# A change to a kernel

A Trainium2 kernel in Tile. Each change is traced through the code before it is run; then its result is given, and at the end why.

## The inputs

The reference program's inputs, by name, type and shape:

~~~text
L0_attn_a_x: float32 [4, 512, 128]
L0_attn_a_W: float32 [400, 128]
L0_attn_b_Wi: float32 [128, 128]
L0_attn_b_Wf: float32 [128, 128]
L0_attn_b_Wg: float32 [128, 128]
L0_attn_b_conv_i: float32 [128, 4]
L0_attn_b_conv_f: float32 [128, 4]
L0_attn_b_g_norm_weight: float32 [128]
L0_attn_b_Wo: float32 [128, 128]
L0_ffn_gate_w: float32 [8, 128]
L0_ffn_expert_bias: float32 [8]
L0_ffn_w1: float32 [8, 128, 352]
L0_ffn_w2: float32 [8, 352, 128]
L0_ffn_w3: float32 [8, 128, 352]
~~~

## The kernel

This version passes the check below. Parts that the changes do not touch are left out, as marked.

~~~python
from contextlib import ExitStack
import concourse.bass as bass
import concourse.tile as tile
from concourse import mybir
from concourse.masks import make_identity
from concourse._compat import with_exitstack
FP = mybir.dt.float32
BF = mybir.dt.bfloat16
I32 = mybir.dt.int32
AF = mybir.ActivationFunctionType
ALU = mybir.AluOpType
AX = mybir.AxisListType
PSUM = bass.MemoryType.PSUM
P = 128
LN_EPS = 1e-5
ATT_EPS = 1e-7
RMS_EPS = 1e-5
NEG = -1.0e30
LOW = -3.0e38
ET = mybir.EngineType
@with_exitstack
def kernel_body(
# ... lines 23 to 39 left out
):
    nc = tc.nc
    B, T, C = x.shape
    NB = T // P
    NH = W.shape[0] - 3 * C
    HS = C // NH
    HV = HS + 1
    NG = NH // 4
    NE, _, HID = w1.shape
    CK = conv_i.shape[1]
    FCH = [(f, min(P, HID - f)) for f in range(0, HID, P)]
    f0l = FCH[-1][0]
    HT = B // 2 * NB
    NS = (2 * HT * P + NE * (P - 1)) // P
    NJ = (NS + 1) // 2 * 2
    NR = 2 * HT * P
    CW = C + 2
    assert T == 4 * P and C == P and HS == 8 and len(FCH) == 3
    const = ctx.enter_context(tc.tile_pool(name="const", bufs=1))
    resid = ctx.enter_context(tc.tile_pool(name="resid", bufs=B))
    lnp = ctx.enter_context(tc.tile_pool(name="ln", bufs=1))
    rp = ctx.enter_context(tc.tile_pool(name="route", bufs=1))
    ps_r = ctx.enter_context(tc.tile_pool(name="ps_r", bufs=3, space=PSUM))
    ps_1 = ctx.enter_context(tc.tile_pool(name="ps_1", bufs=1, space=PSUM))
    wnat = const.tile([P, 4, C], FP, tag="wnat", name="wnat")
    xs = []
    for b in range(B):
        xb = resid.tile([P, NB, C], FP, tag="x", name=f"x0_{b}")
# ... lines 68 to 74 left out
    gnat = const.tile([NE, C], FP, tag="gnat", name="gnat")
    bias8 = const.tile([P, NE], FP, tag="bias8", name="bias8")
    w13 = const.tile([P, NE, 2, HID], FP, tag="w13", name="w13")
    w2s = const.tile([P, NE, len(FCH), C], FP, tag="w2s", name="w2s")
    hw = const.tile([P, 4, C], FP, tag="hw", name="hw")
    cw = const.tile([P, 2, CK], FP, tag="cw", name="cw")
    gn = const.tile([P, 1], FP, tag="gn", name="gn")
    zero = const.tile([P, C], FP, tag="zero", name="zero")
    spare_rows = const.tile([P, NS, 2], I32, tag="spare_rows", name="spare_rows")
    halves = [(gen, q) for gen in (1, 2) for q in range(2)]
# ... lines 85 to 102 left out
    def clear(h):
        places = xg[h][nrow[h] :].rearrange("(n p) c -> p n c", p=P)
        nc.sync.dma_start(
            out=places[:, :, 0:C], in_=zero.unsqueeze(1).to_broadcast([P, NS, C])
        )
        nc.sync.dma_start(out=places[:, :, C:CW].bitcast(I32), in_=spare_rows)
    ident = const.tile([P, P], FP, tag="ident", name="ident")
    make_identity(nc, ident)
    ones = const.tile([P, P], FP, tag="ones", name="ones")
    nc.gpsimd.memset(ones, 1.0)
    upto = const.tile([P, P], FP, tag="upto", name="upto")
# ... lines 114 to 117 left out
    after = const.tile([P, P], FP, tag="after", name="after")
# ... lines 119 to 122 left out
    negm = const.tile([P, P], FP, tag="negm", name="negm")
    negm4 = const.tile([P, 4, P], BF, tag="negm4", name="negm4")
    identb = const.tile([P, P], BF, tag="identb", name="identb")
    nc.vector.tensor_copy(identb, ident)
    mhalf = const.tile([P, 1], FP, tag="mhalf", name="mhalf")
    nc.vector.memset(mhalf, -0.5)
    aeps = const.tile([P, 1], FP, tag="aeps", name="aeps")
    nc.vector.memset(aeps, ATT_EPS)
    upto_b = const.tile([P, P], BF, tag="upto_b", name="upto_b")
    nc.vector.tensor_tensor(upto_b, upto, ident, ALU.subtract)
    mone = const.tile([P, 1], FP, tag="mone", name="mone")
    nc.vector.memset(mone, -1.0)
    ones_b = const.tile([P, P], BF, tag="ones_b", name="ones_b")
    nc.gpsimd.memset(ones_b, 1.0)
    kidx = const.tile([P, HT], FP, tag="kidx", name="kidx")
    jidx = const.tile([P, NJ], FP, tag="jidx", name="jidx")
    jrow = const.tile([P, NS], FP, tag="jrow", name="jrow")
    unused = const.tile([P, NS], FP, tag="unused", name="unused")
    away = const.tile([P, 2 * HT, NS], BF, tag="away", name="away")
    sidx = const.tile([P, P], FP, tag="sidx", name="sidx")
    pidx = const.tile([P, 1], FP, tag="pidx", name="pidx")
# ... lines 144 to 149 left out
    ):
        nc.gpsimd.iota(
            t, pattern=pattern, base=base, channel_multiplier=by,
            allow_small_or_imprecise_dtypes=True,
        )
    nc.gpsimd.iota(
        kidx, pattern=[[P, HT]], base=0, channel_multiplier=0,
        allow_small_or_imprecise_dtypes=True,
    )
    nc.gpsimd.iota(
        jidx, pattern=[[1, NJ]], base=0, channel_multiplier=0,
        allow_small_or_imprecise_dtypes=True,
    )
    nc.gpsimd.memset(w2s[HID - f0l :, :, len(FCH) - 1, :], 0.0)
    rows = const.tile([P, 2 * HT], I32, tag="rows", name="rows")
    nc.gpsimd.iota(
        rows.rearrange("p (i n) -> p i n", n=NB), pattern=[[T, 4], [1, NB]],
        base=0, channel_multiplier=NB,
    )
# ... lines 169 to 171 left out
    dummy = const.tile([P, 1], FP, tag="dummy", name="dummy")
    def numbered(pool, q):
        xks[q] = [pool.tile([P, HT, CW], FP, tag=f"xk{k}{q}", name=f"xk{k}{q}") for k in range(2)]
        for k in range(2):
            nc.gpsimd.tensor_copy(
                xks[q][k][:, :, C].bitcast(I32), rows[:, k * HT : (k + 1) * HT]
            )
    numbered(const, 0)
    eidx = const.tile([P, NE], FP, tag="eidx", name="eidx")
    for e in range(NE):
        nc.gpsimd.memset(eidx[:, e : e + 1], float(e - NE))
    END = object()
    def ring(nm):
        return ps_r.tile([P, 2, T], FP, tag="r", name=nm)
    def run(stream):
        for _ in stream:
            pass
    def chain(*streams):
        for s in streams:
            yield from s
    def both(*streams):
        streams = list(streams)
        while streams:
            streams = [s for s in streams if next(s, END) is not END]
            yield
    def skip(n):
        for _ in range(n):
            yield
    def normed(xb, dst, nm, wait=0):
        st = lnp.tile([P, NB, nc.vector.BN_STATS_DIM], FP, tag="st", name=f"st_{nm}", bufs=2)
        mv = lnp.tile([P, NB, nc.vector.BN_AGGR_DIM], FP, tag="mv", name=f"mv_{nm}", bufs=2)
        for n in range(NB):
            nc.vector.bn_stats(st[:, n, :], xb[:, n, :])
        for n in range(NB):
            nc.vector.bn_aggr(mv[:, n, :], st[:, n, :])
        rs = lnp.tile([P, NB], FP, tag="rs", name=f"rs_{nm}", bufs=2)
        nc.gpsimd.tensor_scalar(rs, mv[:, :, 1], LN_EPS, None, ALU.add)
        nc.gpsimd.tensor_tensor(rs, rs, mhalf[:, 0:1].to_broadcast([P, NB]), ALU.pow)
        yield from skip(1 + wait)
        for n in range(NB):
            nc.vector.tensor_scalar(
                dst[:, n, :], xb[:, n, :], mv[:, n, 0:1], rs[:, n : n + 1],
                ALU.subtract, ALU.mult,
            )
        yield
    def turned(dst, xn, nm):
        ps = ring(f"ps_{nm}")[:, 0, :]
        for n in range(NB):
            nc.tensor.transpose(ps[:, n * P : (n + 1) * P], xn[:, n, :], ident)
        nc.scalar.copy(dst, ps)
    def busy(ps, n):
        for _ in range(n):
            nc.tensor.matmul(
                ps, ident, ident.unsqueeze(1).to_broadcast([P, ps.shape[1] // P, P]),
                start=True, stop=True,
            )
    gT = const.tile([P, NE], FP, tag="gT", name="gT")
    hsel = const.tile([P, NG], FP, tag="hsel", name="hsel")
    wT = const.tile([P, 4, P], FP, tag="wT", name="wT")
    wfk = const.tile([P, CK, C], FP, tag="wfk", name="wfk")
    def weights():
        pw = ring("pw")
        p4 = pw[:, 0, :].rearrange("p (k c) -> p k c", k=4)
        for k in range(3):
            nc.tensor.transpose(p4[:, k, :], wnat[:, k, :], ident)
        nc.tensor.transpose(p4[:, 3, :NH], wnat[:NH, 3, :], ident[:NH, :NH])
        nc.scalar.copy(wT[:, 0:3, :], p4[:, 0:3, :])
        nc.scalar.copy(wT[:, 3, :NH], p4[:, 3, :NH])
        nc.vector.tensor_reduce(
            hsel, ident.rearrange("p (j g d) -> p g j d", g=NG, d=HS), AX.XY, ALU.add
        )
    def later_weights():
        pw = ring("pw2")
        nc.tensor.transpose(pw[:, 0, 0:NE], gnat, ident[:NE, :NE])
        nc.vector.tensor_copy(gT, pw[:, 0, 0:NE])
        dg = rp.tile([P, CK, C], FP, tag="xn", name="dg")
        nc.vector.tensor_scalar(gn, gn, -0.5, None, ALU.mult)
        nc.gpsimd.tensor_tensor(
            dg, ident.unsqueeze(1).to_broadcast([P, CK, C]),
            cw[:, 1, :].unsqueeze(2).to_broadcast([P, CK, C]), ALU.mult,
        )
        yield
        pc = ring("pc")[:, 0, :]
        nc.tensor.matmul(pc, ones, dg, start=True, stop=True)
        nc.vector.tensor_tensor(
            wfk, pc.rearrange("p (k c) -> p k c", k=CK),
# ... lines 258 to 260 left out
    def attention(first_half_done):
        ctx_a = ExitStack()
        ap1 = ctx_a.enter_context(tc.tile_pool(name="a1", bufs=1))
        ap2 = ctx_a.enter_context(tc.tile_pool(name="a2", bufs=2))
        od = ps_1.tile([P, T], FP, tag="od", name="od")
        oo = ps_1.tile([P, T], FP, tag="oo", name="oo")
        spare, oo = oo[:, (NB - 1) * P :], oo[:, 0 : (NB - 1) * P]
        gst = []
        for k in range(2):
            gs = ap1.tile([P, 4, T], BF, tag=f"gs{k}", name=f"gs{k}")
            gt = ap1.tile([P, 4, T], BF, tag=f"gt{k}", name=f"gt{k}")
            gst.append((gs, gt))
        def clear_gst(k, eng):
            for t, w in zip(gst[k], (1.0019378662109375, -1.0058441162109375)):
                eng.memset(t.rearrange("p j t -> p (j t)").bitcast(FP), w)
        clear_gst(0, nc.vector)
        pairs = [(i, j) for j in range(NB - 1) for i in range(j + 1, NB)]
        NF = NB - 1
        made = {}
        def gates(b):
            xn = ap1.tile([P, NB, C], FP, tag="xn", name=f"xn_a{b}")
            yield from normed(xs[b], xn, f"a{b}")
            if b == 1:
                clear_gst(1, nc.gpsimd)
            xnT = ap1.tile([P, T], FP, tag="xnT", name=f"xnT_{b}")
            turned(xnT, xn, f"a{b}")
            yield
            pr = ring(f"pr_{b}").rearrange("p k (n c) -> p (k n) c", c=2 * P)
            vg = wT.rearrange("p k c -> p (k c)")[:, 2 * P : 3 * P + NH]
            for n in range(NB):
                nc.tensor.matmul(
                    pr[:, n, 0 : C + NH], xnT[:, n * P : (n + 1) * P], vg, start=True, stop=True
                )
            r = pr[:, :, C : C + NH]
            lq = ap1.tile([P, NB * NH], FP, tag="lq", name=f"lq_{b}")
            rneg = ap1.tile([P, NB * NH], FP, tag="rneg", name=f"rneg_{b}")
            lq3, rneg3 = (t.rearrange("p (n h) -> p n h", n=NB) for t in (lq, rneg))
            nc.vector.tensor_scalar(lq3, r, 0.0, None, ALU.min)
            nc.vector.scalar_tensor_tensor(rneg3, lq3, 2.0, r, ALU.mult, ALU.subtract)
            nc.scalar.activation(rneg, rneg, AF.Exp)
            nc.scalar.activation(rneg, rneg, AF.Ln, bias=ones[:, 0:1])
            v = ap2.tile([P, NB, NH, HV], FP, tag="v", name=f"v_{b}", bufs=3)
# ... lines 303 to 306 left out
            yield
            nc.vector.tensor_tensor(lq, lq, rneg, ALU.subtract)
            pp = ring(f"pqk_{b}")
            for w in range(2):
                nc.tensor.matmul(pp[:, w, :], wT[:, w, :], xnT, start=True, stop=True)
            qT = ap2.tile([P, T], FP, tag="qT", name=f"qT_{b}", bufs=3)
            nc.scalar.copy(qT, pp[:, 0, :])
            yield
            kf = ap2.tile([P, T], FP, tag="kf", name=f"kf_{b}", bufs=3)
            nc.vector.tensor_copy(kf, pp[:, 1, :])
            yield
            pg = ring(f"pG_{b}")
            n0, n1, n2 = NB * NH, NF * NH, (NF - 1) * NH
            pe = pg[:, 0, 0 : n0 + n1 + n2]
            nc.tensor.matmul(pe[:, 0:n0], upto, lq, start=True, stop=True)
            nc.tensor.matmul(pe[:, n0 : n0 + n1], after, lq[:, 0:n1], start=True, stop=True)
            nc.tensor.matmul(pe[:, n0 + n1 :], ones, lq[:, NH : NH + n2], start=True, stop=True)
            if b == 0:
                busy(ring("busy_3")[:, 0, :], 2)
            G3 = ap1.tile([P, 3, NB * NH], BF, tag="G3", name=f"G3_{b}")
            rest = ap1.tile([P, NB * NH], FP, tag="rest", name=f"rest_{b}")
            nc.vector.tensor_copy(
                G3[:, 0, :].rearrange("p (g j n) -> p g j n", g=NG, n=NB),
                pe[:, 0:n0].rearrange("p (n j g) -> p g j n", n=NB, g=NG),
            )
            nc.vector.tensor_tensor(
                rest.rearrange("p (g j n) -> p g j n", g=NG, n=NB),
                pe[:, 0:n0].rearrange("p (n j g) -> p g j n", n=NB, g=NG),
                G3[:, 0, :].rearrange("p (g j n) -> p g j n", g=NG, n=NB), ALU.subtract,
            )
            nc.vector.tensor_copy(G3[:, 1, :], rest)
            nc.vector.tensor_tensor(G3[:, 2, :], rest, G3[:, 1, :], ALU.subtract)
            ab = ap2.tile([P, NF * NH + n1 + n2], FP, tag="ab", name=f"ab_{b}", bufs=3)
            nc.scalar.activation(ab, pe[:, NH:], AF.Exp)
            yield
            pt3 = ring(f"pg3_{b}")[0 : NB * NH, 0, 0 : 3 * P].rearrange("p (r t) -> p r t", r=3)
            for k in range(3):
                nc.tensor.matmul(pt3[:, k, :], G3[:, k, :], identb, start=True, stop=True)
            if b == 0:
                busy(ring("busy_4")[:, 0, :], 1)
            GT = ap1.tile([NB * NH, 3, P], BF, tag="GT", name=f"GT_{b}")
            nc.scalar.copy(GT, pt3)
            gd = tc.dram_tile([NB * NH, 3, P], BF, name=f"gd_{b}")
            nc.sync.dma_start(out=gd, in_=GT)
            gs, gt = gst[b % 2]
            other = nc.scalar if b == 0 else nc.sync
            for g in range(NG):
                rows = gd[4 * NB * g : 4 * NB * (g + 1)].rearrange("m r t -> r m t")
                for r0, dst, dma in ((0, gs, nc.sync), (3, gt, other)):
                    dma.dma_start(
                        out=dst[32 * g + r0 : 32 * g + r0 + 3].rearrange(
                            "p j (n t) -> p (j n) t", t=P
                        ),
                        in_=rows,
                    )
            yb = ap2.tile([P, NB, NH, HV], FP, tag="yb", name=f"yb_{b}", bufs=3)
            o = ap2.tile([P, len(pairs), NH, HV], FP, tag="vo", name=f"vo_{b}", bufs=3)
            a3 = ab.rearrange("p (k h) -> p k h", h=NH)
            made[b] = (qT, kf, v, o, a3, yb)
            yield
            for k, (i, j) in enumerate(pairs):
                if i == j + 1:
                    src, by = v[:, j, :, :], NF + j
                else:
                    src, by = o[:, k - 1, :, :], 2 * NF + i - 2
                nc.gpsimd.tensor_tensor(
                    o[:, k, :, :], src, a3[:, by, :].unsqueeze(2).to_broadcast([P, NH, HV]),
                    ALU.mult,
                )
                if k % 2:
                    yield
        def absolute(dst, src):
            nc.vector.tensor_scalar(
                dst.bitcast(I32), src.bitcast(I32), 0x7FFFFFFF, None, ALU.bitwise_and
            )
        ROUND = (
# ... lines 383 to 386 left out
        AT = {(t, 0): (0, t * P) for t in range(NB)}
        AT.update({(1, 1): (1, 0), (2, 1): (1, P), (3, 1): (1, 2 * P), (3, 3): (1, 3 * P)})
        AT.update({(2, 2): (2, 0), (3, 2): (2, P)})
        def keys(b, g):
            kT = ap2.tile([P, T], FP, tag="kT", name=f"kT_{b}_{g}")
            nc.gpsimd.tensor_scalar(kT, made[b][1], hsel[:, g : g + 1], None, ALU.mult)
            return kT
        def decay(b, g, half, dec):
            gs, gt = gst[b % 2]
            pd = ring(f"pd_{b}_{g}_{half}")
            for k in range(2):
                i = 2 * half + k
                nc.tensor.matmul(pd[:, k, :], identb, negm4, start=True, stop=False)
                for hh in range(4):
                    r, t = slice(32 * g, 32 * g + 6), slice(i * P, (i + 1) * P)
                    nc.tensor.matmul(
                        pd[:, k, hh * P : (hh + 1) * P], gs[r, hh, t], gt[r, hh, t],
                        start=False, stop=(hh == 3),
                    )
            nc.scalar.activation(
                dec[:, 2 * half : 2 * half + 2, :, :],
                pd.rearrange("p k (h t) -> p k h t", h=4), AF.Exp,
            )
        def scores(b, g, qT, kT, rnd):
            sp = [ring(f"s_{b}_{g}_{rnd}_{pair}") for pair in range(2)]
            n = 0
            for s, t0, tn in ROUND[rnd]:
                for hh in range(4):
                    r = slice(32 * hh, 32 * hh + 32)
                    nc.tensor.matmul(
                        sp[hh // 2][:, hh % 2, n : n + tn * P], kT[r, s * P : (s + 1) * P],
                        qT[r, t0 * P : (t0 + tn) * P], start=True, stop=True,
                    )
                n += tn * P
            pas = []
            for pair in range(2):
                pa = ap2.tile([P, 2, n], FP, tag=f"p{rnd}{pair}", name=f"p_{b}_{g}_{rnd}_{pair}")
                absolute(pa, sp[pair][:, :, 0:n])
                pas.append(pa)
            return pas
        def squared(pas):
            for pa in pas:
                nc.scalar.activation(pa, pa, AF.Square, bias=aeps)
        def faded(pas, rnd, dec):
            for pair, pa in enumerate(pas):
                hs = slice(2 * pair, 2 * pair + 2)
                if rnd == 1:
                    d = pa.rearrange("p u (k c) -> p u k c", c=P)[:, :, 0::3, :]
                    e = dec[:, 1::2, hs, :].rearrange("p k u c -> p u k c")
                else:
                    d, e = pa[:, :, 0:P], dec[:, rnd, hs, :]
                nc.gpsimd.tensor_tensor(d, d, e, ALU.mult)
        def values(g, v, o, tiles, jobs):
            for i, j in jobs:
                rnd, c = AT[i, j]
                for hh in range(4):
                    h = NG * hh + g
                    rows = slice(32 * hh, 32 * hh + HV)
                    p = tiles[rnd][hh // 2][:, hh % 2, c : c + P]
                    if i == j:
                        nc.tensor.matmul(
                            od[rows, i * P : (i + 1) * P], v[:, i, h, :], p,
                            start=True, stop=True,
                        )
                    else:
                        nc.tensor.matmul(
                            oo[rows, (i - 1) * P : i * P], o[:, pairs.index((i, j)), h, :], p,
                            start=(j == 0), stop=(j == i - 1),
                        )
        def sums(b, g):
            oos = ap2.tile([P, (NB - 1) * P], FP, tag="oos", name=f"oos_{b}_{g}")
            nc.vector.tensor_copy(oos, oo)
            ods = ap2.tile([P, T], FP, tag="ods", name=f"ods_{b}_{g}")
            nc.scalar.copy(ods, od)
            return oos, ods
        def outputs(b, g, ab, yb, oos, ods):
            pt = ring(f"pt_{b}_{g}").rearrange("p k (n c) -> p (k n) c", c=P)
            for i in range(NB - 1):
                nc.tensor.transpose(pt[:, NB + i, :], oos[:, i * P : (i + 1) * P], ident)
            for i in range(NB):
                nc.tensor.transpose(pt[:, i, :], ods[:, i * P : (i + 1) * P], ident)
            pt = pt.rearrange("p n (h w) -> p n h w", h=4)
            yo = ap1.tile([P, NB - 1, 4, HV], FP, tag="yo", name=f"yo_{b}_{g}")
            nc.vector.tensor_tensor(
                yo, pt[:, NB : 2 * NB - 1, :, 0:HV],
                ab[:, 0 : NB - 1, g::NG].unsqueeze(3).to_broadcast([P, NB - 1, 4, HV]),
                ALU.mult,
            )
            nc.vector.tensor_copy(yb[:, 0, g::NG, :], pt[:, 0, :, 0:HV])
            nc.vector.tensor_tensor(yb[:, 1:, g::NG, :], pt[:, 1:NB, :, 0:HV], yo, ALU.add)
        def finish(b, yb):
            rc = ap1.tile([P, NB * NH], FP, tag="rc", name=f"rc_{b}")
            y = yb.rearrange("p n h w -> p (n h) w")
            nc.vector.reciprocal(rc, y[:, :, HS])
            yield
            nc.vector.tensor_tensor(
                y[:, :, 0:HS], y[:, :, 0:HS],
                rc.unsqueeze(2).to_broadcast([P, NB * NH, HS]), ALU.mult,
            )
            yield
            x4 = xs[b].rearrange("p n (h d) -> p (n h) d", d=HS)
            nc.vector.tensor_tensor(x4, x4, y[:, :, 0:HS], ALU.add)
            yield
        steps = [(b, g) for b in range(B) for g in range(NG)]
        NST = len(steps)
        kts, decs, got = {}, {}, {}
        ahead = [gates(b) for b in range(B)]
        ends, second, held = [], iter(()), []
        next(ahead[0])
        next(ahead[0])
        nc.vector.memset(od, 0.0)
        nc.vector.memset(oo, 0.0)
        nc.vector.tensor_scalar(negm, upto, -NEG, NEG, ALU.mult, ALU.add)
        nc.vector.tensor_copy(negm4, negm.unsqueeze(1).to_broadcast([P, 4, P]))
        busy(ring("busy_1")[:, 0, :], 2)
        next(ahead[0])
        busy(ring("busy_2")[:, 0, :], 1)
        while 0 not in made:
            next(ahead[0])
        kts[0] = keys(*steps[0])
        later_loads()
        def point(n, k):
            for b, st in enumerate(ahead):
                if NG * (b - 1) - 3 <= n < NG * max(b, 1) and (b < 2 or k % 2):
                    next(st, None)
            if k % 2 == 0:
                for st in ends:
                    next(st, None)
            if n > 2 * NG + 2 or (n, k) > (NG + 3, 0) and not held:
                piece = next(second, None)
                if piece == "dma" and k % 2:
                    next(second, None)
                if piece == "first":
                    held.append(n)
        def decays(n):
            decs[n] = ap2.tile([P, NB, 4, P], FP, tag="dec", name=f"dec_{n}")
            for half in range(2):
                decay(*steps[n], half, decs[n])
        for n in range(NST + 2):
            on, prev = n < NST, 0 <= n - 1 < NST
            b, g = steps[min(n, NST - 1)]
            if n + 1 < NST:
                kts[n + 1] = keys(*steps[n + 1])
            tiles = got[n] = {}
            if on:
                tiles[0] = scores(b, g, made[b][0], kts[n], 0)
                squared(tiles[0])
            if prev:
                vb, vg = steps[n - 1]
                v, o = made[vb][2:4]
                values(vg, v, o, got[n - 1], ((0, 0), (1, 0), (2, 0), (1, 1), (2, 1)))
            point(n, 0)
            if on:
                tiles[1] = scores(b, g, made[b][0], kts[n], 1)
                squared(tiles[1])
                if n == 0:
                    decays(0)
                    busy(ring("busy_5")[:, 0, :], 3)
                faded(tiles[0], 0, decs[n])
            if prev:
                values(vg, v, o, got[n - 1], ((3, 0), (3, 1), (3, 2)))
            point(n, 1)
            if on:
                tiles[2] = scores(b, g, made[b][0], kts[n], 2)
            if prev:
                values(vg, v, o, got[n - 1], ((2, 2), (3, 3)))
                busy(spare, 2)
                copied = sums(vb, vg)
            if n + 1 < NST:
                decays(n + 1)
                if n < 2:
                    busy(ring(f"busy_{6 + n}")[:, 0, :], 3)
            point(n, 2)
            if on:
                squared(tiles[2])
                for r in (1, 2):
                    faded(tiles[r], r, decs[n])
            if n >= 2:
                tb, tg = steps[n - 2]
                outputs(tb, tg, *made[tb][4:6], *last)
                if tg == NG - 1:
                    ends.append(finish(tb, made[tb][5]))
            if prev:
                last = copied
            point(n, 3)
            if n == NG + 1:
                run(late)
            if n == NG:
                late = later_weights()
                next(late)
                second = first_half_done()
                for h in halves:
                    clear(h)
        for st in ends:
            run(st)
        ctx_a.close()
        return second
    def seqs(q):
        return list(range(q * B // 2, (q + 1) * B // 2))
    def route(gen, q, got, early=False):
# ... lines 587 to 589 left out
        st = lnp.tile([P, HT, nc.vector.BN_STATS_DIM], FP, tag="str", name=f"st_{nm}")
        mv = lnp.tile([P, HT, nc.vector.BN_AGGR_DIM], FP, tag="mvr", name=f"mv_{nm}")
        rs = lnp.tile([P, HT], FP, tag="rsr", name=f"rs_{nm}")
        xnT = rp.tile([P, HT, P], FP, tag="xnT", name=f"xnT_{nm}")
        def stats(k):
            for n in range(NB):
                nc.vector.bn_stats(st[:, k * NB + n, :], xs[bs[k]][:, n, :])
            for n in range(NB):
                nc.vector.bn_aggr(mv[:, k * NB + n, :], st[:, k * NB + n, :])
            cols = slice(k * NB, (k + 1) * NB)
            nc.gpsimd.tensor_scalar(rs[:, cols], mv[:, cols, 1], LN_EPS, None, ALU.add)
            nc.gpsimd.tensor_tensor(
                rs[:, cols], rs[:, cols], mhalf[:, 0:1].to_broadcast([P, NB]), ALU.pow
            )
        def apply(k):
            for n in range(NB):
                c = k * NB + n
                nc.vector.tensor_scalar(
                    xn[:, c, :], xs[bs[k]][:, n, :], mv[:, c, 0:1], rs[:, c : c + 1],
                    ALU.subtract, ALU.mult,
                )
        def turn(k):
            cols = slice(k * NB, (k + 1) * NB)
            turned(
                xnT[:, cols, :].rearrange("p n t -> p (n t)"), xn[:, cols, :], f"{nm}_{k}"
            )
            nc.scalar.copy(xk[1][:, cols, 0:C], xn[:, cols, :])
        stats(0)
        yield
        if early:
# ... lines 620 to 627 left out
            turn(1)
        else:
            stats(1)
            yield
# ... lines 632 to 639 left out
        yield
        pl = ring(f"pl_{nm}")[:, 0, 0 : HT * NE].rearrange("p (n e) -> p n e", e=NE)
        for n in range(HT):
            nc.tensor.matmul(pl[:, n, :], xnT[:, n, :], gT, start=True, stop=True)
        def small(tag, dt=FP):
            return rp.tile([P, HT, NE], dt, tag=tag, name=f"{tag}_{nm}")
        def col(tag, dt=FP):
            return rp.tile([P, HT], dt, tag=tag, name=f"{tag}_{nm}")
        def wide(c):
            return c.unsqueeze(2).to_broadcast([P, HT, NE])
        def each(c):
            return c.unsqueeze(1).to_broadcast([P, HT, NE])
        sc, key, tmp = (small(t) for t in ("sc", "key", "tmp"))
        both_hot, both_tmp = (
            rp.tile([P, 2, HT, NE], FP, tag=t, name=f"{t}_{nm}") for t in ("hot12", "tmp12")
        )
        hot1, hot2 = both_hot[:, 0], both_hot[:, 1]
        hot = rp.tile([P, HT + 1, NE], BF, tag="hot", name=f"hot_{nm}")
# ... lines 658 to 660 left out
        if not early:
            yield
        nc.vector.tensor_reduce(mx, pl, AX.X, ALU.max)
        nc.vector.tensor_tensor(sc, pl, wide(mx), ALU.subtract)
        if early:
            nc.scalar.activation(sc, sc, AF.Exp)
        else:
            nc.scalar.activation(tmp, sc, AF.Silu, bias=ones[:, 0:1], scale=-1.0)
            nc.scalar.activation(sc, sc, AF.Silu, bias=mone)
        yield
        if not early:
            nc.vector.reciprocal(tmp, tmp)
            nc.vector.tensor_tensor(sc, sc, tmp, ALU.mult)
        nc.vector.tensor_reduce(mx, sc, AX.X, ALU.add)
        nc.vector.reciprocal(mx, mx)
        nc.vector.tensor_tensor(sc, sc, wide(mx), ALU.mult)
        nc.vector.tensor_tensor(key, sc, each(bias8), ALU.add)
        yield
        best = col("best")
        for k, h in enumerate((hot1, hot2)):
            if k:
                nc.vector.scalar_tensor_tensor(key, hot1, LOW, key, ALU.mult, ALU.add)
            nc.vector.tensor_reduce(best, key, AX.X, ALU.max)
            nc.vector.tensor_tensor(tmp, key, wide(best), ALU.is_equal)
            nc.vector.tensor_tensor(tmp, tmp, each(eidx), ALU.mult)
            nc.vector.tensor_reduce(best, tmp, AX.X, ALU.min)
            nc.vector.tensor_tensor(h, wide(best), each(eidx), ALU.is_equal)
            if k:
                nc.vector.tensor_tensor(hot[:, 0:HT, :], hot1, hot2, ALU.add)
            yield
        for k, h in enumerate((hot1, hot2)):
            nc.vector.tensor_tensor(tmp, sc, h, ALU.mult)
            nc.vector.tensor_reduce(xk[k][:, :, C + 1], tmp, AX.X, ALU.add)
        for k in range(0 if early else 2):
            nc.sync.dma_start(
                out=xg[gen, q][k * HT * P : (k + 1) * HT * P, :].rearrange(
                    "(n p) c -> p n c", p=P
                ),
                in_=xk[k],
            )
        yield from skip(1 if early else 4)
        bank = ring(f"pp_{nm}")
        busy(bank[:, 1, :], 1)
        pp = bank[:, 0, 0 : (HT + 1) * NE].rearrange("p (n e) -> p n e", e=NE)
        nc.tensor.matmul(pp, upto_b, hot, start=True, stop=False)
        for d in range(1, HT + 1):
            nc.tensor.matmul(
                pp[:, d:, :], ones_b, hot[:, 0 : HT + 1 - d, :], start=False, stop=(d == HT)
            )
        yield
        cmp_ = rp.tile([P, NE, HT], FP, tag="cmp", name=f"cmp_{nm}")
# ... lines 712 to 715 left out
        nb = rp.tile([P, NE], FP, tag="nb", name=f"nb_{nm}")
        nc.vector.tensor_reduce(nb, cmp_, AX.X, ALU.add)
        end = rp.tile([P, NE], FP, tag="end", name=f"end_{nm}")
        nc.vector.tensor_tensor_scan(end, ones[:, 0:NE], nb, 0.0, ALU.mult, ALU.add)
        nc.vector.tensor_tensor(nb, end, nb, ALU.subtract)
        place = small("place")
        nc.vector.scalar_tensor_tensor(
            place, each(nb), float(P), pp[:, 0:HT, :], ALU.mult, ALU.add
        )
        yield
        past = rp.tile([P, NJ, NE], FP, tag="past", name=f"past_{nm}")
# ... lines 727 to 730 left out
        ex = rp.tile([P, NJ], FP, tag="ex", name=f"ex_{nm}")
        nc.vector.tensor_reduce(ex, past, AX.X, ALU.add)
        offs = rp.tile([P, NJ, 2], I32, tag="offs", name=f"offs_{nm}", bufs=2)
        for k, step in enumerate((2 * HID, len(FCH) * C)):
            nc.vector.tensor_scalar(
                offs[:, :, k], ex, float(NE - 1), float(step), ALU.min, ALU.mult
            )
        jp = rp.tile([P, 2 * HT], FP, tag="jp", name=f"jp_{nm}")
        pi = rp.tile([P, 2 * HT], I32, tag="pi", name=f"pi_{nm}", bufs=2)
# ... lines 740 to 761 left out
        sp, off = (rp.tile([P, 2 * HT], FP, tag=t, name=f"{t}_{nm}") for t in ("sp", "off"))
# ... lines 763 to 767 left out
        at = rp.tile([P, 2 * HT, 2, NS], BF, tag="at", name=f"at_{nm}")
        def every(c):
            return c.unsqueeze(2).to_broadcast([P, 2 * HT, NS])
# ... lines 771 to 778 left out
        def count(m):
            for k in range(4):
                nc.tensor.matmul(
                    pi_, hits[m // 4][:, k, :], at[:, m + k, :, :],
                    start=(m + k == 0), stop=(m + k == 2 * HT - 1),
                )
        for m in range(0, 2 * HT, 4):
            hit = rp.tile([P, 4, P], BF, tag="hit", name=f"hit_{nm}_{m}", bufs=3)
# ... lines 787 to 798 left out
        from_ = rp.tile([P, NS], I32, tag="from", name=f"from_{nm}", bufs=2)
        part = rp.tile([P, NS], FP, tag="part", name=f"part_{nm}")
# ... lines 801 to 806 left out
        yield
    def alone(put, group, why, apart=False):
        if not apart:
            nc.gpsimd.memset(dummy, 0.0)
        tc.declare_no_dep(put.ins, group=group, reason=why)
        tc.add_to_no_dep_group(group, put.ins)
    def behind(ld, puts, why):
        for put in puts:
            tc.add_manual_dep(
                ld.ins, put.name,
                mybir.DependencyInfo(mybir.DependencyClass.Sync, mybir.DependencyReason.DATA),
                reason=why,
            )
    def expert_pools():
        fp1 = ctx.enter_context(tc.tile_pool(name="f1", bufs=1))
        fp2 = ctx.enter_context(tc.tile_pool(name="f2", bufs=2))
        numbered(fp1, 1)
        HP = len(FCH) * P
        NHB = 4
        hs_ = []
        for k in range(NHB):
            h = fp1.tile([P, HP], FP, tag=f"h{k}", name=f"h{k}")
            nc.gpsimd.memset(h[:, HID:], 0.0)
            hs_.append(h)
        GR = 4
        loaded = {}
        def fetch(gen, q, j):
            t = fp2.tile([P, CW], FP, tag="xb", name=f"xb_{gen}_{q}_{j}", bufs=22)
            loaded[gen, q, j] = t
            if (gen, q) == (1, 0):
                ld = nc.sync.dma_start(out=t, in_=xg[gen, q][j * P : (j + 1) * P, :])
                behind(ld, gots[gen, q][1], "every row is in its place")
                return
            nc.gpsimd.indirect_dma_start(
                out=t, out_offset=None, in_=xg[gen, q],
                in_offset=bass.IndirectOffsetOnAxis(ap=gots[gen, q][1][:, j : j + 1], axis=0),
            )
        def begin(gen, q, slow=False):
            for j in range(2 * GR):
                fetch(gen, q, j)
                yield "dma"
                if slow:
                    yield
        def blocks(gen, q, got, side, points):
# ... lines 851 to 855 left out
            def turn_x(u):
                n = min(GR, NS - u * GR)
                pt = ring(f"px_{nm}_{u}")[:, 0, :].rearrange("p (n c) -> p n c", c=C)
                for k in range(n):
                    nc.tensor.transpose(
                        pt[:, k, :], loaded[gen, q, u * GR + k][:, 0:C], ident
                    )
                t = fp2.tile([P, GR, P], FP, tag="xT", name=f"xT_{nm}_{u}")
                nc.vector.tensor_copy(t[:, 0:n, :], pt[:, 0:n, :])
                for k in range(n):
                    xT[u * GR + k] = t[:, k, :]
            def first(j):
# ... lines 868 to 889 left out
                sl = fp2.tile([P, HID], FP, tag="sl", name=f"sl_{nm}_{j}")
# ... lines 891 to 894 left out
            def turn_and_second(j, dma):
                bank = ps_1.tile([P, T], FP, tag=("od", "oo")[j % 2], name=f"pb_{nm}_{j}")
# ... lines 897 to 912 left out
                if turns:
                    hT[jt] = fp2.tile([P, HP], FP, tag="hT", name=f"hT_{nm}_{jt}", bufs=3)
                    nc.scalar.copy(hT[jt], bank[:, 0:HP])
                if seconds:
                    yb[js] = fp2.tile([P, C], FP, tag="yb", name=f"yb_{nm}_{js}", bufs=8)
                    nc.scalar.copy(yb[js], py)
            def send(j):
                put = nc.gpsimd.indirect_dma_start(
                    out=yg[gen, q], out_offset=bass.IndirectOffsetOnAxis(
                        ap=loaded[gen, q, j][:, C : C + 1].bitcast(I32), axis=0),
                    in_=yb[j], in_offset=None,
                )
                alone(
                    put, f"send_{nm}", "no two results have the same row, but unread ones",
                    (gen, q) != (1, 0) and j + 6 + 2 * GR < NS,
                )
                sent.append(put.ins)
# ... lines 930 to 945 left out
        def combine(gen, q, got, i, store):
            nm, b = f"{gen}_{q}_{i}", seqs(q)[i]
            yk = []
            for k in range(2):
                t = fp1.tile([P, NB, C], FP, tag=f"yk{k}{i}", name=f"yk{k}_{nm}")
# ... lines 951 to 966 left out
    def recurrence_pools():
        hp = ctx.enter_context(tc.tile_pool(name="h", bufs=1))
        PAD = CK - 1
        def hgrn(b):
            xn = hp.tile([P, NB, C], FP, tag="xn", name=f"xn_h{b}", bufs=2)
            yield from normed(xs[b], xn, f"h{b}", 1)
            yield from skip(2)
            xnT = hp.tile([P, PAD + T], FP, tag="xnT", name=f"xnT_h{b}", bufs=2)
            nc.gpsimd.memset(xnT[:, 0:PAD], 0.0)
            turned(xnT[:, PAD:], xn, f"h{b}")
            def full(tag):
                return hp.tile([P, T], FP, tag=tag, name=f"{tag}_{b}", bufs=2)
            raw = hp.tile([P, PAD + T], FP, tag="raw", name=f"raw_{b}", bufs=2)
# ... lines 980 to 1033 left out
            ym = hp.tile([P, NB, C], FP, tag="ym", name=f"ym_{b}", bufs=2)
            nc.scalar.copy(ym, pss[:, 1, :].rearrange("p (n c) -> p n c", c=C))
            rr = hp.tile([P, NB], FP, tag="rr", name=f"rr_{b}", bufs=2)
# ... lines 1037 to 1052 left out
        rest = attention(lambda: route(1, 0, gots[1, 0], early=True))
# ... lines 1054 to 1068 left out
        rest = chain(rest, begin(1, 0))
# ... lines 1070 to 1083 left out
_INS = [
# ... lines 1085 to 1088 left out
_OUTS = [((4, 512, 128), "float32")]
def kernel(**inputs):
# ... lines 1091 to 1097 left out
    for name in _INS:
        a = _np.ascontiguousarray(inputs[name])
        arrays[f"in_{name}_dram"] = a
        args.append(nc.dram_tensor(f"in_{name}_dram", a.shape, _mybir.dt.from_np(a.dtype), kind="ExternalInput").ap())
    for i, (shape, dtype) in enumerate(_OUTS):
        dt = _mybir.dt.from_np(_np.dtype(dtype))
        args.append(nc.dram_tensor(f"out_{i}_dram", shape, dt, kind="ExternalOutput").ap())
# ... lines 1105 to 1110 left out
~~~

## The check

Each version is built for the chip and then run in the instruction-level simulator with its race detector on. The run must end, and the outputs must be finite and agree with the reference within bounds. A version can fail by a data race, a semaphore race, a deadlock, NaN or inf, wrong values, a read of memory that it has not written, or a refusal by the build. The simulator fills memory that was never written with NaN and refuses most reads of bytes that still belong to an earlier tile. Tile gives a tile its slot at its first write; tiles of one tag take their slots in the order in which the code first writes them, while other ready work may be reordered; a deadlock over slots is found when the kernel is built. The race detector takes semaphore waits and drains, with what follows from them, as order. Queue order serves between TensorE's matmuls and transposes, except in the row-tile case below; on another engine it does not order a compute instruction's write after an earlier compute instruction's read, whatever the distance. It also counts as data races, when nothing orders them, two engines on one PSUM bank and 32-partition quadrant, reads included; two matmuls from different row tiles of one tiling mode into one bank and quadrant; and two Pool instructions in which different Q7 cores both read or both write the same 16 partitions, the cores being counted from each operand's start partition. A wait on an engine's compute instruction covers its earlier compute instructions. Most reads of SBUF or PSUM bytes last written under another tensor's name are refused, padding included.

## Change 1, to the kernel above

~~~diff
--- before.py
+++ after.py
@@ -267,21 +267,24 @@
         spare, oo = oo[:, (NB - 1) * P :], oo[:, 0 : (NB - 1) * P]
         gst = []
         for k in range(2):
-            gs = ap1.tile([P, 4, T], BF, tag=f"gs{k}", name=f"gs{k}")
+            gs = ap1.tile([P, T], BF, tag=f"gs{k}", name=f"gs{k}")
             gt = ap1.tile([P, 4, T], BF, tag=f"gt{k}", name=f"gt{k}")
             gst.append((gs, gt))
-        def clear_gst(k, eng):
-            for t, w in zip(gst[k], (1.0019378662109375, -1.0058441162109375)):
-                eng.memset(t.rearrange("p j t -> p (j t)").bitcast(FP), w)
-        clear_gst(0, nc.vector)
+        of_rows = ap1.tile([P, 2], FP, tag="of_rows", name="of_rows")
+        of_head = ap1.tile([P, 2, 4], FP, tag="of_head", name="of_head")
+        for k in range(2):
+            own = ident.rearrange("p (g x j) -> p j g x", g=NG, j=4)[:, :, :, 3 * k : 3 * k + 3]
+            nc.vector.tensor_reduce(of_head[:, k, :], own, AX.XY, ALU.add)
+        nc.vector.tensor_reduce(of_rows, of_head, AX.X, ALU.add)
+        nc.vector.tensor_scalar(of_head[:, 0, :], of_head[:, 0, :], -1.0, None, ALU.mult)
+        G3 = ap1.tile([P, NB, NG, 32], BF, tag="G3", name="G3")
+        nc.vector.memset(G3.rearrange("p n g r -> p (n g r)").bitcast(FP), 0.0)
         pairs = [(i, j) for j in range(NB - 1) for i in range(j + 1, NB)]
         NF = NB - 1
         made = {}
         def gates(b):
             xn = ap1.tile([P, NB, C], FP, tag="xn", name=f"xn_a{b}")
             yield from normed(xs[b], xn, f"a{b}")
-            if b == 1:
-                clear_gst(1, nc.gpsimd)
             xnT = ap1.tile([P, T], FP, tag="xnT", name=f"xnT_{b}")
             turned(xnT, xn, f"a{b}")
             yield
@@ -323,42 +326,35 @@
             nc.tensor.matmul(pe[:, n0 + n1 :], ones, lq[:, NH : NH + n2], start=True, stop=True)
             if b == 0:
                 busy(ring("busy_3")[:, 0, :], 2)
-            G3 = ap1.tile([P, 3, NB * NH], BF, tag="G3", name=f"G3_{b}")
-            rest = ap1.tile([P, NB * NH], FP, tag="rest", name=f"rest_{b}")
-            nc.vector.tensor_copy(
-                G3[:, 0, :].rearrange("p (g j n) -> p g j n", g=NG, n=NB),
-                pe[:, 0:n0].rearrange("p (n j g) -> p g j n", n=NB, g=NG),
-            )
-            nc.vector.tensor_tensor(
-                rest.rearrange("p (g j n) -> p g j n", g=NG, n=NB),
-                pe[:, 0:n0].rearrange("p (n j g) -> p g j n", n=NB, g=NG),
-                G3[:, 0, :].rearrange("p (g j n) -> p g j n", g=NG, n=NB), ALU.subtract,
-            )
-            nc.vector.tensor_copy(G3[:, 1, :], rest)
-            nc.vector.tensor_tensor(G3[:, 2, :], rest, G3[:, 1, :], ALU.subtract)
+            rest = ap1.tile([P, NB, NG, 4], FP, tag="rest", name=f"rest_{b}")
+            G = pe[:, 0:n0].rearrange("p (n j g) -> p n g j", n=NB, g=NG)
+            nc.vector.tensor_copy(G3[:, :, :, 0:4], G)
+            nc.vector.tensor_tensor(rest, G, G3[:, :, :, 0:4], ALU.subtract)
+            nc.vector.tensor_copy(G3[:, :, :, 4:8], rest)
+            nc.vector.tensor_tensor(G3[:, :, :, 8:12], rest, G3[:, :, :, 4:8], ALU.subtract)
+            nc.vector.tensor_copy(G3[:, :, :, 12:24], G3[:, :, :, 0:12])
             ab = ap2.tile([P, NF * NH + n1 + n2], FP, tag="ab", name=f"ab_{b}", bufs=3)
             nc.scalar.activation(ab, pe[:, NH:], AF.Exp)
             yield
-            pt3 = ring(f"pg3_{b}")[0 : NB * NH, 0, 0 : 3 * P].rearrange("p (r t) -> p r t", r=3)
-            for k in range(3):
-                nc.tensor.matmul(pt3[:, k, :], G3[:, k, :], identb, start=True, stop=True)
+            pt3 = ring(f"pg3_{b}")[:, 0, :]
+            for n in range(NB):
+                nc.tensor.matmul(
+                    pt3[:, n * P : (n + 1) * P], G3[:, n].rearrange("p g r -> p (g r)"), identb,
+                    start=True, stop=True,
+                )
             if b == 0:
                 busy(ring("busy_4")[:, 0, :], 1)
-            GT = ap1.tile([NB * NH, 3, P], BF, tag="GT", name=f"GT_{b}")
+            GT = ap1.tile([P, T], BF, tag="GT", name=f"GT_{b}")
             nc.scalar.copy(GT, pt3)
-            gd = tc.dram_tile([NB * NH, 3, P], BF, name=f"gd_{b}")
-            nc.sync.dma_start(out=gd, in_=GT)
             gs, gt = gst[b % 2]
-            other = nc.scalar if b == 0 else nc.sync
-            for g in range(NG):
-                rows = gd[4 * NB * g : 4 * NB * (g + 1)].rearrange("m r t -> r m t")
-                for r0, dst, dma in ((0, gs, nc.sync), (3, gt, other)):
-                    dma.dma_start(
-                        out=dst[32 * g + r0 : 32 * g + r0 + 3].rearrange(
-                            "p j (n t) -> p (j n) t", t=P
-                        ),
-                        in_=rows,
-                    )
+            nc.vector.tensor_scalar(
+                gs, GT, of_rows[:, 0:1], of_rows[:, 1:2], ALU.mult, ALU.add
+            )
+            for j in range(4):
+                nc.vector.tensor_scalar(
+                    gt[:, j, :], GT, of_head[:, 1, j : j + 1], of_head[:, 0, j : j + 1],
+                    ALU.mult, ALU.add,
+                )
             yb = ap2.tile([P, NB, NH, HV], FP, tag="yb", name=f"yb_{b}", bufs=3)
             o = ap2.tile([P, len(pairs), NH, HV], FP, tag="vo", name=f"vo_{b}", bufs=3)
             a3 = ab.rearrange("p (k h) -> p k h", h=NH)
@@ -396,53 +392,56 @@
             pd = ring(f"pd_{b}_{g}_{half}")
             for k in range(2):
                 i = 2 * half + k
+                r, t = slice(32 * g, 32 * g + 24), slice(i * P, (i + 1) * P)
                 nc.tensor.matmul(pd[:, k, :], identb, negm4, start=True, stop=False)
-                for hh in range(4):
-                    r, t = slice(32 * g, 32 * g + 6), slice(i * P, (i + 1) * P)
-                    nc.tensor.matmul(
-                        pd[:, k, hh * P : (hh + 1) * P], gs[r, hh, t], gt[r, hh, t],
-                        start=False, stop=(hh == 3),
-                    )
+                nc.tensor.matmul(pd[:, k, :], gs[r, t], gt[r, :, t], start=False, stop=True)
             nc.scalar.activation(
                 dec[:, 2 * half : 2 * half + 2, :, :],
                 pd.rearrange("p k (h t) -> p k h t", h=4), AF.Exp,
             )
         def scores(b, g, qT, kT, rnd):
-            sp = [ring(f"s_{b}_{g}_{rnd}_{pair}") for pair in range(2)]
+            width = sum(tn for _, _, tn in ROUND[rnd]) * P
+            hn = 2 * T // width
+            sp = [
+                ring(f"s_{b}_{g}_{rnd}_{u}").rearrange("p k (h c) -> p (k h) c", c=width)
+                for u in range(4 // hn)
+            ]
             n = 0
             for s, t0, tn in ROUND[rnd]:
                 for hh in range(4):
                     r = slice(32 * hh, 32 * hh + 32)
                     nc.tensor.matmul(
-                        sp[hh // 2][:, hh % 2, n : n + tn * P], kT[r, s * P : (s + 1) * P],
+                        sp[hh // hn][:, hh % hn, n : n + tn * P], kT[r, s * P : (s + 1) * P],
                         qT[r, t0 * P : (t0 + tn) * P], start=True, stop=True,
                     )
                 n += tn * P
             pas = []
-            for pair in range(2):
-                pa = ap2.tile([P, 2, n], FP, tag=f"p{rnd}{pair}", name=f"p_{b}_{g}_{rnd}_{pair}")
-                absolute(pa, sp[pair][:, :, 0:n])
+            for u in range(4 // hn):
+                pa = ap2.tile([P, hn, n], FP, tag=f"p{rnd}{u}", name=f"p_{b}_{g}_{rnd}_{u}")
+                absolute(pa, sp[u])
                 pas.append(pa)
             return pas
         def squared(pas):
             for pa in pas:
                 nc.scalar.activation(pa, pa, AF.Square, bias=aeps)
-        def faded(pas, rnd, dec):
-            for pair, pa in enumerate(pas):
-                hs = slice(2 * pair, 2 * pair + 2)
+        def faded(pas, rnd, dec, eng):
+            hn = 4 // len(pas)
+            for u, pa in enumerate(pas):
+                hs = slice(hn * u, hn * u + hn)
                 if rnd == 1:
                     d = pa.rearrange("p u (k c) -> p u k c", c=P)[:, :, 0::3, :]
                     e = dec[:, 1::2, hs, :].rearrange("p k u c -> p u k c")
                 else:
                     d, e = pa[:, :, 0:P], dec[:, rnd, hs, :]
-                nc.gpsimd.tensor_tensor(d, d, e, ALU.mult)
+                eng.tensor_tensor(d, d, e, ALU.mult)
         def values(g, v, o, tiles, jobs):
             for i, j in jobs:
                 rnd, c = AT[i, j]
                 for hh in range(4):
                     h = NG * hh + g
                     rows = slice(32 * hh, 32 * hh + HV)
-                    p = tiles[rnd][hh // 2][:, hh % 2, c : c + P]
+                    hn = 4 // len(tiles[rnd])
+                    p = tiles[rnd][hh // hn][:, hh % hn, c : c + P]
                     if i == j:
                         nc.tensor.matmul(
                             od[rows, i * P : (i + 1) * P], v[:, i, h, :], p,
@@ -514,7 +513,7 @@
                     next(st, None)
             if n > 2 * NG + 2 or (n, k) > (NG + 3, 0) and not held:
                 piece = next(second, None)
-                if piece == "dma" and k % 2:
+                if piece == "dma" and (k % 2 or n + 1 >= NST):
                     next(second, None)
                 if piece == "first":
                     held.append(n)
@@ -542,7 +541,8 @@
                 if n == 0:
                     decays(0)
                     busy(ring("busy_5")[:, 0, :], 3)
-                faded(tiles[0], 0, decs[n])
+                fader = nc.gpsimd if n + 2 < NST else nc.vector
+                faded(tiles[0], 0, decs[n], fader)
             if prev:
                 values(vg, v, o, got[n - 1], ((3, 0), (3, 1), (3, 2)))
             point(n, 1)
@@ -550,7 +550,8 @@
                 tiles[2] = scores(b, g, made[b][0], kts[n], 2)
             if prev:
                 values(vg, v, o, got[n - 1], ((2, 2), (3, 3)))
-                busy(spare, 2)
+                if n < 3 or n > 11:
+                    busy(spare, 2)
                 copied = sums(vb, vg)
             if n + 1 < NST:
                 decays(n + 1)
@@ -560,7 +561,7 @@
             if on:
                 squared(tiles[2])
                 for r in (1, 2):
-                    faded(tiles[r], r, decs[n])
+                    faded(tiles[r], r, decs[n], fader)
             if n >= 2:
                 tb, tg = steps[n - 2]
                 outputs(tb, tg, *made[tb][4:6], *last)
~~~

### Trace

1. Hunks in order.
- H1: `gs` shrinks to [P, T] bf16; `clear_gst` goes; new `of_rows`, `of_head`, and one persistent `G3` [P, NB, NG, 32] bf16, zeroed once.
- H2: `clear_gst(1, nc.gpsimd)` removed.
- H3: `G3` filled in columns 0:24 of each group; `pt3` takes a whole bank; `GT` is [P, T]; the DRAM bounce `gd` is replaced by five VectorE `tensor_scalar`.
- H4: `decay` uses one 24-row matmul; `scores` packs `hn` heads per ring tile; `faded` and `values` follow `hn`.
- H5: `point` steps `second` twice more often.
- H6 to H8: `fader` engine; fewer `busy(spare, 2)`.

2. Constants: C = 128, HS = 8, NH = 16, NG = 4, NB = 4, T = 512, B = 4, NST = 16. A ring tile [P, 2, 512] fp32 is two banks of 2 KiB.

3. Masks. `"p (g x j) -> p j g x"` gives x = 128/16 = 8, column 32g + 4x + j. With r = p mod 32 = 4x + j, `of_head[p, 0, j]` is 1 for x in 0..2 and matching j, and `of_head[p, 1, j]` is 1 for x in 3..5. `of_rows[:, 0]` is 1 for r in 0..11 and `of_rows[:, 1]` for r in 12..23. Is the sum taken before the negation? The `tensor_reduce(of_rows, of_head, ...)` line precedes the multiply by -1.0, and Tile orders that write after the read. `ident` is written by `make_identity` earlier. Closed.

4. `G3`. The memset views 512 bf16 as 256 fp32 and covers the tile under its own name. Columns 0:4, 4:8, 8:12 hold high, middle and low parts for head j; 12:24 repeat them; 24:32 stay zero. The head order `(n j g)` matches `h = NG * hh + g`. The copy 0:12 to 12:24 reads and writes disjoint elements, 24 bytes apart. For b = 1 the writes hit the same tile that the matmuls of b = 0 read, a write-after-read on one tile that Tile tracks.

5. `pt3`. Four matmuls, lhsT [128, 128] bf16, each into 128 columns of one bank with `start=True`. All span 128 rows, so queue order serves. Each clears the bank's bits but not data, and nothing accumulates. `GT[32g + r, t]` then holds part r of group g, exact in bf16; all 128 partitions are written.

6. `gs` and `gt`. `gs` = GT on rows 0..11, 1 on rows 12..23, 0 on 24..31. `gt[:, j]` = -1 on rows 0..11 of head j, GT on rows 12..23 of head j, 0 elsewhere. The product over 24 rows gives G_j[t] - G_j[s]. The old memset constants decode as 0x3F803F80 (pairs of +1) and 0xBF80BF80 (pairs of -1): `gs` rows 0..2 were G and 3..5 were +1, `gt` rows 0..2 were -1 and 3..5 were G, also G[t] - G[s]. The values agree. Both pointer scalars are fp32 and start at partition 0. Every byte is written before `decay`, so losing `clear_gst` leaves nothing unwritten.

7. `decay`. `matmul(pd[:, k, :], gs[r, t], gt[r, :, t], start=False, stop=True)` starts at partition 0, 32, 64 or 96, K = 24, output 512 columns, one bank. It follows a full 128-row `identb` matmul with `start=True` in the same bank, which sets the bits on all columns. That pair is a 128-row mode and a 32-row mode, not two row tiles of one tiling mode; within one `pd` only one g appears, hence one row tile. The race rule does not count it.

8. `scores`: what is `width` per round? `ROUND` (lines 383 to 386) is left out; its widths are fixed by printed lines instead. `AT` puts round 0 at columns 0, P, 2P, 3P, round 1 at 0, P, 2P, 3P, and round 2 at `(2, 2): (2, 0)` and `(3, 2): (2, P)`. `faded` takes `0::3` of round 1 against two `dec` blocks, which fits four blocks. The ten causal pairs are 4 + 4 + 2. So widths are 512, 512, 256, and `hn = 2 * T // width` is 2, 2, 4.

9. Rounds 0 and 1. `c=width` = 512 gives h = 1, view [P, 2, 512]; `sp[hh // 2][:, hh % 2]` is the old layout. Heads 0..3 land in tile 0 bank 0, tile 0 bank 1, tile 1 bank 0, tile 1 bank 1: one row tile per bank.

10. Round 2. One ring tile, view `p (k h) c` with c = 256, h = 2, shape [P, 4, 256]. Index hh maps to k = hh // 2, h = hh % 2:
- hh = 0: bank 0, columns 0..255, operands on partitions 0..31.
- hh = 1: bank 0, columns 256..511, operands on partitions 32..63.
- hh = 2: bank 1, columns 0..255, partitions 64..95.
- hh = 3: bank 1, columns 256..511, partitions 96..127.
Each has lhsT `kT[r, s * P : (s + 1) * P]` of shape [32, 128], so its output covers all four PSUM quadrants. However round 2 is split into entries, hh = 0 and hh = 1 write the same bank.

11. Does anything order hh = 0 against hh = 1? They are consecutive TensorE matmuls in the same 32-row tiling mode at row tiles 0 and 1. The Trainium skill, "PSUM — Partial Sum Buffer", states that different row tiles cannot access one bank at the same time, that software must synchronise them, and that such writes were measured to raise a collision error. Tile gives two TensorE instructions queue order only, and here both write disjoint columns of the same tile, so no semaphore lies between them. The Trainium skill, "TensorE: Matmul & The Clock Gate", shows row-tiled matmuls starting a few nanoseconds apart and overlapping. The check counts two matmuls from different row tiles of one tiling mode into one bank and quadrant, when nothing orders them, as a data race. The old code kept each head in its own bank through `sp[hh // 2][:, hh % 2, ...]`; that separation is lost for round 2. It is met at n = 0 in `scores(b, g, made[b][0], kts[n], 2)`, and again for hh = 2 and 3.

12. `faded` and `values` for round 2: `len(pas)` = 1, hn = 4, `pa[:, :, 0:P]` against `dec[:, 2, 0:4, :]`, both [P, 4, 128]; `values` reads `tiles[2][0][:, hh, c : c + P]`. The indices are consistent. Tag `p20` grows to 4 KiB while `p21` disappears. `gs` saves 6 KiB in all, `G3` and `GT` grow under 1 KiB each, so SBUF use falls.

13. `fader` is set under `if on` before its later use, also under `if on`; VectorE serves n = 14 and 15 with both SBUF inputs starting at partition 0. Dropping `busy(spare, 2)` removes warm-up matmuls whose output nobody reads.

14. H5: from n = 15 on, a "dma" piece triggers an extra `next(second, None)` at every k. What `second` yields lies partly in left-out lines (1054 to 1070); the printed `begin` fetches eight tiles into a tag with `bufs=22`, which shows no slot shortage.

15. Weighing. The gate arithmetic, masks and `decay` close on printed lines, and no printed line shows a build refusal. The one fault is the round-2 packing of row tiles 0/1 into bank 0 and 2/3 into bank 1, present on every schedule from the first step of the attention loop. The forecast is a data race of the PSUM bank-conflict kind, reported before any output is compared.

Verdict before the run: it fails with a data race (chance of passing: 5 in 100).

### Result

The version failed with a data race.

~~~text
PsumBankConflict: PSUM bank conflict (core 0): PE WRITE(s_0_0_2_0_375) and the earlier PE WRITE(s_0_0_2_0_375) both use PSUM bank 0, partitions 0-31, and nothing orders them: the earlier instruction is PE instruction #66 and engine PE is only synchronized with PE instructions through #54. PSUM collision: two Tensor Engine matmuls from different row tiles (stationary operands at SBUF partitions 0 and 32, tiling mode 32x128) write the same PSUM bank quadrant (partitions 0-127 and 0-127) without ordering. The PE array runs different row tiles of one tiling mode concurrently; on trn2 this is NRT error 1004 (PSUM_COLLISION) at 4 or more fp32 columns per matmul and silently wrong sums at 1-2 columns.
Prior Instruction I-376 :  PE Matmult wait:S[Activation_49]>=14 out=[dt.float32@s_0_0_2_0_375_set:[[1024, 128], [1, 256]]] in=[dt.float32@qT_0_253_set+256:[[512, 32], [1, 256]], dt.float32@kT_0_0_288_set+256:[[512, 32], [1, 128]]] start_tensor_calc=True stop_tensor_calc=True tile_size=(32, 128) tile_position=(0, 0) 
Current Instruction I-377 :  PE Matmult out=[dt.float32@s_0_0_2_0_375_set+256:[[1024, 128], [1, 256]]] in=[dt.float32@qT_0_253_set+16640:[[512, 32], [1, 256]], dt.float32@kT_0_0_288_set+16640:[[512, 32], [1, 128]]] start_tensor_calc=True stop_tensor_calc=True tile_size=(32, 128) tile_position=(32, 0) 
~~~

## Trying a fix

Steps 10 and 11 found it: the message's I-376 and I-377 are hh = 0 and 1 of round 2, stationary rows from partitions 0 and 32, writing `s_0_0_2_0_375` at 0 and +256 of one bank. With no wait or explicit drain between their matmuls, the four row tiles here need four banks, hence two ring tiles.

~~~diff
--- before.py
+++ after.py
@@ -403,8 +403,5 @@
             width = sum(tn for _, _, tn in ROUND[rnd]) * P
             hn = 2 * T // width
-            sp = [
-                ring(f"s_{b}_{g}_{rnd}_{u}").rearrange("p k (h c) -> p (k h) c", c=width)
-                for u in range(4 // hn)
-            ]
+            sp = [ring(f"s_{b}_{g}_{rnd}_{pair}") for pair in range(2)]
             n = 0
             for s, t0, tn in ROUND[rnd]:
@@ -412,5 +409,5 @@
                     r = slice(32 * hh, 32 * hh + 32)
                     nc.tensor.matmul(
-                        sp[hh // hn][:, hh % hn, n : n + tn * P], kT[r, s * P : (s + 1) * P],
+                        sp[hh // 2][:, hh % 2, n : n + tn * P], kT[r, s * P : (s + 1) * P],
                         qT[r, t0 * P : (t0 + tn) * P], start=True, stop=True,
                     )
@@ -419,5 +416,6 @@
             for u in range(4 // hn):
                 pa = ap2.tile([P, hn, n], FP, tag=f"p{rnd}{u}", name=f"p_{b}_{g}_{rnd}_{u}")
-                absolute(pa, sp[u])
+                for k in range(0, hn, 2):
+                    absolute(pa[:, k : k + 2, :], sp[(hn * u + k) // 2][:, :, 0:n])
                 pas.append(pa)
             return pas
~~~

Each of the four heads again has its own bank in every round, while round 2 keeps its single four-head `pa`, filled by two `absolute` calls, so `squared`, `faded` and `values` stay as changed. Round 2 takes two ring tiles from three slots, as in the passing kernel; SBUF is unchanged. The remaining risk is a second fault hidden so far, in the new gate arithmetic or in the denser stepping of `second`, whose pieces rest partly on left-out lines. Chance of passing: 82 in 100.

The patched version passed the check.

The run confirms that a bank per head in `scores` clears the conflict; nothing ran on a chip. The patch cures it: the matmuls of different row tiles no longer share a bank in round 2. It gives up that round's single ring tile and single `absolute`, but keeps the four-head `pa`, so `squared` and `faded` still work once in that round. The pass covers the gate arithmetic and the denser stepping of `second` only as parts of the whole; no run tested them alone.

## Why change 1 failed

The rule comes from the Trainium skill, "PSUM — Partial Sum Buffer": different row tiles of one tiling mode run concurrently and may not write one bank and quadrant unsynchronised; Tile leaves two such matmuls to queue order. That page gives error 1004 on trn2 for such a pair at 4 or more fp32 columns per matmul, and these have 256 (not run on a chip). Before the change, `sp[hh // 2][:, hh % 2, ...]` on two unreshaped ring tiles gave each head its own bank, whatever the round's width.

The trace in hindsight. Steps 10 and 11 decided it. Step 8 inferred the widths from `AT` and `faded` because `ROUND` is left out; the message confirms 256 for round 2, as one entry, which settles step 10's "However round 2 is split". Step 7 raised no doubt over the 24-row `decay` matmul; the patched version keeps that matmul and passes, so its reading is borne out for the check. Step 1's "twice more often" overstates H5: the extra `next` is added only at even `k`, from n = 15 on, and only after a "dma" piece. Step 14 looked in the wrong place: the `second` that `point` steps is `route(1, 0, gots[1, 0], early=True)`, whose "dma" pieces lie in its left-out lines, while `begin` is chained on only after `attention` returns. The effect of H5 therefore cannot be followed in print; the patched version keeps that condition and passes. The trace named no second fault, and the run showed none.

To carry over. When a change packs several matmul outputs more tightly into a PSUM tile, map each output to its bank for every width the loop takes, and check that matmuls of one tiling mode whose operands start at different row tiles land in different banks or different 32-partition quadrants of PSUM, or have a synchronisation between them; disjoint columns of one bank do not separate them.
